# A change to a kernel

A Trainium2 kernel in raw Bass. Each change is traced through the code before it is run; then its result is given, and at the end why.

## The inputs

From the reference program:

~~~python
kernel_name = 'mk_adaln_d1_jaxref_r4_543b01'
~~~

The reference program's inputs, by name, type and shape:

~~~text
L0_attn_x: float32 [8, 512, 256]
L0_attn_norm_w: float32 [256]
L0_attn_W_in: float32 [256, 1024]
L0_attn_conv_w: float32 [512, 1, 4]
L0_attn_conv_b: float32 [512]
L0_attn_W_x: float32 [512, 96]
L0_attn_W_dt: float32 [64, 512]
L0_attn_b_dt: float32 [512]
L0_attn_A_log: float32 [512, 16]
L0_attn_D_skip: float32 [512]
L0_attn_W_out: float32 [512, 256]
L0_ffn_Wg: float32 [256, 8]
L0_ffn_gamma: float32 [8, 256]
L0_ffn_beta: float32 [8, 256]
L0_ffn_W1: float32 [8, 256, 1024]
L0_ffn_b1: float32 [8, 1024]
L0_ffn_W2: float32 [8, 1024, 256]
L0_ffn_b2: float32 [8, 256]
L0_c: float32 [8, 256]
L0_wmod: float32 [256, 1536]
~~~

## The kernel

This version passes the check below. Parts that the changes do not touch are left out, as marked.

~~~python
import concourse.bass as bass
from concourse import mybir
from contextlib import ExitStack
F32 = mybir.dt.float32
U32 = mybir.dt.uint32
I32 = mybir.dt.int32
ALU = mybir.AluOpType
ACT = mybir.ActivationFunctionType
AX = mybir.AxisListType
NB, L, D = 8, 512, 256
DIN, NS, R, K = 512, 16, 64, 4
E, F = 8, 1024
P = 128
NTOK = NB * L
CH = DIN // P
TI = L // P
DC = D // P
# ... lines 18 to 22 left out
PAD = K - 1
RING = 2 * CH
LN_EPS, FFN_EPS = 1e-5, 1e-6
P_LINKS, O_LINKS = 3, 17
def adaln_kernel(nc, x, norm_w, W_in, conv_w, conv_b, W_x, W_dt, b_dt, A_log, D_skip, W_out,
# ... lines 28 to 30 left out
    mod_d = dram("mod_d", (NB, 6 * D))
    b_d = dram("b_d", (NB, NS, L))
# ... lines 33 to 38 left out
    with ctx:
        def sb(name, shape, dt=F32, stack=ctx):
            return stack.enter_context(nc.sbuf_tensor(name, shape, dt))
        def sem(name):
            return ctx.enter_context(nc.semaphore(name))
        ident = sb("ident", [P, P])
# ... lines 45 to 48 left out
        psum = ctx.enter_context(nc.psum_tensor("psum", [P, 8, 512], F32))
        T = psum[:, 0:4, :]
        Q = psum[:, 4:8, :]
        stage_a(nc, ctx, sem, ident, oh, wts, T, Q, mod_d, b_d, h_d, xhat_d, base_d, slotx_d,
                x, norm_w, W_in, conv_w, conv_b, W_x, W_dt, b_dt, A_log, D_skip, W_out, Wg, cT, wmod)
        with ExitStack() as held:
# ... lines 55 to 61 left out
            stage_b(nc, sem, ident, oh, slots, tile_expert, psum, xhat_d, slotx_d,
                    w1_sb, w2_sb, b1_sb, b2_sb, gam, bet, W1, W2, b1, b2, gamma, beta, weights_in)
            stage_c(nc, sem, ident, tile_expert, psum, slotx_d, sloty_d, w1_sb, w2_sb, b1_sb, b2_sb, gam, bet)
        stage_d(nc, sem, slots, wts, mod_d, base_d, sloty_d, out)
def stage_a(nc, ctx, sem, ident, oh, wts, T, Q, mod_d, b_d, h_d, xhat_d, base_d, slotx_d,
            x, norm_w, W_in, conv_w, conv_b, W_x, W_dt, b_dt, A_log, D_skip, W_out, Wg, cT, wmod):
    with ExitStack() as own:
        def sb(name, shape, dt=F32):
            return own.enter_context(nc.sbuf_tensor(name, shape, dt))
        win = sb("win", [P, DC, 2 * DIN])
# ... lines 72 to 75 left out
        nw = sb("nw", [P, DC])
# ... lines 77 to 83 left out
        xin = sb("xin", [P, TI, D])
        hmod = sb("hmod", [P, TI, D])
        xres = sb("xres", [P, TI, D])
        hres = sb("hres", [P, TI, D])
        modp = sb("modp", [P, 2, D])
        modo = sb("modo", [P, 4, D])
        xn = sb("xn", [P, TI, D])
        xnT = sb("xnT", [P, DC, L])
        xipad = sb("xipad", [P, CH, PAD + L])
        xc = sb("xc", [P, 2, CH, L])
        sz = sb("sz", [P, 2, CH, L])
        xd = sb("xd", [XD, L])
        ct = sb("ct", [P, 2, TI, NS])
        dt = sb("dt", [P, 2, CH, L])
        u = sb("u", [P, 2, CH, L])
        brep = sb("brep", [P, 4, L])
        dA = sb("dA", [P, RING, L])
        dBu = sb("dBu", [P, RING, L])
        hs = sb("hs", [P, 2, CH, L])
        y = sb("y", [P, TI, DIN])
        gT = sb("gT", [P, CH, L])
# ... lines 105 to 111 stand in the diff
        tmp = sb("tmp", [P, 4, TI])
        ssq = sb("ssq", [P, TI])
        sc = sb("sc", [P, TI, E])
        top = sb("top", [P, TI, 8])
        tix = sb("tix", [P, TI, 8], U32)
        tif = sb("tif", [P, TI, 2])
        vd = sb("vd", [P, 4, TI])
        spare = sb("spare", [P, 1])
        eps = sb("eps", [P, 2, TI])
        cts = xn[:, 0, 0:DC * NB].rearrange("p (k b) -> p k b", k=DC)
        wmod_sb = hs[:, :, :, :].rearrange("p a c l -> p (a c l)")[:, 0:DC * 6 * D].rearrange("p (k n) -> p k n", k=DC)
        m8 = y[0:NB, :, :].rearrange("p a b -> p (a b)")[:, 0:6 * D]
        m8n = gT[0:NB, 0, 0:2 * D].rearrange("p (a d) -> p a d", a=2)
        zrow = dt[:, 0, :, :].rearrange("p c l -> p (c l)")
        s_w = sem("weights_loaded")
        s_ct = sem("c_loaded")
        s_id = sem("ident_steps")
        s_csilu = sem("c_silu")
        s_modps = sem("mod_ps")
        s_m8 = sem("mod_rows_copied")
        s_modr = sem("mod_rows_ready")
        s_modst = sem("mod_stored")
# ... lines 134 to 137 left out
        s_hst = sem("h_stored")
# ... lines 139 to 143 left out
        s_rms = sem("rms_rstd")
        s_xn = sem("xn_ready")
        s_xntp = sem("xnT_ps")
        s_xnt = sem("xnT_ready")
        s_xip = sem("xi_ps")
        s_xi = sem("xi_ready")
# ... lines 150 to 169 left out
        s_g = sem("skip_added")
        s_gate = sem("gated")
        s_op = sem("out_ps")
        s_x1 = sem("x1_ready")
        s_ln2r = sem("ln2_rstd")
        s_xf = sem("xf_ready")
        s_ln3r = sem("ln3_rstd")
        s_xh = sem("xhat_ready")
        s_xhst = sem("xhat_stored")
        s_xftp = sem("xfT_ps")
        s_xft = sem("xfT_ready")
        s_scp = sem("scores_ps")
        s_vd = sem("top_difference")
        s_ve = sem("top_exp")
        s_base = sem("base_ready")
        s_bast = sem("base_stored")
        s_act = sem("act_links")
        def after(eng, s, value):
            if not (isinstance(value, int) and value <= 0):
                eng.wait_ge(s, value)
        def immediate(eng):
# ... lines 191 to 201 stand in the diff
        def _(sp):
            sp.dma_start(cts, cT.rearrange("(k p) b -> p k b", p=P)).then_inc(s_ct, 16)
            sp.dma_start(wmod_sb, wmod.rearrange("(k p) n -> p k n", p=P)).then_inc(s_ct, 16)
            for dst, src in ((win[:, :, :], W_in.rearrange("(k p) n -> p k n", p=P)),
                             (wx[:, :, :], W_x.rearrange("(k p) n -> p k n", p=P)),
                             (wdt[:, :], W_dt), (wout[:, :, :], W_out.rearrange("(k p) n -> p k n", p=P)),
                             (wg[:, :, :], Wg.rearrange("(k p) n -> p k n", p=P)),
                             (nw[:, :], norm_w), (cw[:, :, :], conv_w), (cb[:, :], conv_b),
                             (bdt[:, :], b_dt), (dsk[:, :], D_skip), (aneg[:, :, :], A_log)):
                sp.dma_start(dst, src).then_inc(s_w, 16)
            sp.wait_ge(s_const, 1)
            zsrc = zrow.rearrange("p (a d) -> p a d", d=D)
            per = CH * L // D
            for k in range(NSLOT // per):
                sp.dma_start(slotx_d[k * per * P:(k + 1) * per * P, :].rearrange("(p a) d -> p a d", p=P),
                             zsrc).then_inc(s_zero, 16)
            sp.wait_ge(s_modr, 1)
            sp.dma_start(mod_d, m8).then_inc(s_modst, 16)
            sp.wait_ge(s_modst, 16)
            sp.wait_ge(s_zero, 16 * (NSLOT // per))
            def mod_rows(n, first, count, dst):
# ... lines 223 to 226 left out
            def load(n):
                immediate(sp)
                after(sp, s_h, n)
                sp.dma_start(xin[:, :, :], rows(x, n)).then_inc(s_pload, 16)
                sp.dma_start(**mod_rows(n, 0, 2, modp[:, :, :])).then_inc(s_pload, 16)
            def store_h(n):
                immediate(sp)
                sp.wait_ge(s_h, n + 1)
                sp.dma_start(rows(h_d, n), hmod[:, :, :]).then_inc(s_hst, 16)
            def load_o(n):
                immediate(sp)
                sp.wait_ge(s_hst, 16 * (n + 1))
                after(sp, s_base, n)
                sp.dma_start(**mod_rows(n, 2, 4, modo[:, :, :])).then_inc(s_oload, 16)
                sp.dma_start(xres[:, :, :], rows(x, n)).then_inc(s_oload, 16)
                sp.dma_start(hres[:, :, :], rows(h_d, n)).then_inc(s_oload, 16)
            def store_b(n):
                immediate(sp)
                sp.wait_ge(s_xd, n + 1)
                sp.dma_start(b_d[bass.ds(n, 1), :, :].rearrange("a s l -> (a s) l"), xd[R:R + NS, :]).then_inc(s_bst, 16)
            def load_brep(n, s):
                immediate(sp)
                if s == 0:
                    sp.wait_ge(s_bst, 16 * (n + 1))
                after(sp, s_dBu, n * UNITS + 4 * (s - 3))
                sp.dma_start(brep[:, s % 4, :], b_d[bass.ds(n, 1), s, :].to_broadcast([P, L])).then_inc(s_br[s % 4], 16)
            def store_xhat(n):
                immediate(sp)
                sp.wait_ge(s_xh, n + 1)
                sp.dma_start(rows(xhat_d, n), xh[:, :, :]).then_inc(s_xhst, 16)
            def store_base(n):
                immediate(sp)
                sp.wait_ge(s_base, n + 1)
                sp.dma_start(rows(base_d, n), x1[:, :, :]).then_inc(s_bast, 16)
# ... lines 261 to 276 stand in the diff
                        immediate(sp)
# ... lines 278 to 284 stand in the diff
                store_base(NB - 1)
                sp.wait_ge(s_xhst, 16 * NB)
                sp.wait_ge(s_bast, 16 * NB)
            sequences(sp, prologue, body, epilogue)
        @block.gpsimd
        def _(pool):
            pool.memset(zrow, 0.0)
            pool.memset(mhalf[:, :], -0.5)
            pool.memset(eps[:, 0, :], LN_EPS)
            pool.memset(eps[:, 1, :], FFN_EPS)
            pool.iota(iota8[:, :], [[1, E]], base=0, channel_multiplier=0, allow_small_or_imprecise_dtypes=True)
            pool.memset(xipad[:, :, 0:PAD], 0.0).then_inc(s_const, 1)
            pool.memset(ident[:, :], 0.0).then_inc(s_id, 1)
            pool.wait_ge(s_id, 1)
            pool.affine_select(out=ident[:, :], in_=ident[:, :], compare_op=ALU.not_equal, fill=1.0, base=0,
                               pattern=[[-1, P]], channel_multiplier=1).then_inc(s_id, 1)
            def ln1(n):
                pool.wait_ge(s_ln1, n + 1)
                rstd_p(n, 0, mv[:, 0, :, 1], eps[:, 0, :], s_ln1r)
            def rms(n):
                pool.wait_ge(s_sq, n + 1)
                rstd_p(n, 3, ssq[:, :], eps[:, 0, :], s_rms)
            pl, ol = sem("pool_links_p"), sem("pool_links_o")
            def rstd_on(s, count, which, src, add, ready):
                nc.gpsimd.tensor_tensor(tmp[:, which, :], src, add, ALU.add).then_inc(s, 1)
                pool.wait_ge(s, count)
                nc.gpsimd.tensor_tensor(rs[:, which, :], tmp[:, which, :], mhalf[:, :], ALU.pow).then_inc(ready, 1)
            def rstd_p(n, which, src, add, ready):
                rstd_on(pl, 2 * n + (1 if which == 0 else 2), which, src, add, ready)
            def gate(n, p):
                for c in range(CH):
                    pool.wait_ge(s_g, n * CH + c + 1)
                    nc.gpsimd.tensor_tensor(gT[:, c, :], gT[:, c, :], sz[:, p, c, :], ALU.mult).then_inc(s_gate, 1)
            def ln2(n):
                pool.wait_ge(s_x1, n + 1)
                rstd_on(ol, 2 * n + 1, 1, mv[:, 1, :, 1], eps[:, 0, :], s_ln2r)
            def ln3(n):
                pool.wait_ge(s_xf, n + 1)
                rstd_on(ol, 2 * n + 2, 2, mv[:, 2, :, 1], eps[:, 1, :], s_ln3r)
            def inputs(n, p, s):
                pool.wait_ge(s_br[s % 4], 16 * (n * (NS // 4) + s // 4 + 1))
                for c in range(CH):
                    i = s * CH + c
                    if s == 0:
                        pool.wait_ge(s_u, n * CH + c + 1)
# ... lines 330 to 350 stand in the diff
                ln3(NB - 1)
            sequences(pool, prologue, body, epilogue)
        @block.scalar
        def _(act):
            act.wait_ge(s_ct, 32)
            nc.scalar.activation(cts, cts, ACT.Silu).then_inc(s_csilu, 1)
            for j in range(3):
                act.wait_ge(s_modps, j + 1)
                nc.scalar.activation(m8[:, j * 512:(j + 1) * 512], Q[0:NB, j, :], ACT.Copy).then_inc(s_m8, 1)
            act.wait_ge(s_w, 16 * 11)
            nc.scalar.activation(aneg[:, :, :], aneg[:, :, :], ACT.Exp).then_inc(s_aexp, 1)
            act.wait_ge(s_aexp, 1)
            nc.scalar.activation(aneg[:, :, :], aneg[:, :, :], ACT.Copy, scale=-1.0).then_inc(s_aexp, 1)
# ... lines 364 to 369 stand in the diff
            def norm(n):
                act.wait_ge(s_rms, n + 1)
                for i in range(TI):
                    last = nc.scalar.activation(xn[:, i, :], hmod[:, i, :], ACT.Copy, scale=rs[:, 3, i:i + 1])
                last.then_inc(s_xn, 1)
# ... lines 375 to 386 stand in the diff
                    nc.scalar.activation(sz[:, p, c, :], Q[:, c, :], ACT.Silu).then_inc(s_z, 1)
                for c in range(CH):
                    act.wait_ge(s_tap, n * CH * K + CH * (K - 1) + c + 1)
                    nc.scalar.activation(xc[:, p, c, :], xc[:, p, c, :], ACT.Silu).then_inc(s_xc, 1)
            def xd_copy(n):
                act.wait_ge(s_xdp, n + 1)
                after(act, s_bst, 16 * n)
                nc.scalar.activation(xd[:, :], Q[0:XD, 0, :], ACT.Copy).then_inc(s_xd, 1)
            def c_copy(n, p):
                act.wait_ge(s_cp, n + 1)
                nc.scalar.activation(ct[:, p, :, :], Q[:, 1, 0:TI * XD].rearrange("p (i n) -> p i n", i=TI)[:, :, R + NS:XD],
                                     ACT.Copy).then_inc(s_c, 1)
            def softplus(n, p):
                for c in range(CH):
                    q = Q[:, (c + 2) % 4, :]
                    act.wait_ge(s_dtp, n * CH + c + 1)
                    nc.scalar.activation(u[:, p, c, :], q, ACT.Abs, bias=bdt[:, c:c + 1]).then_inc(s_act, 1)
                    nc.scalar.activation(dt[:, p, c, :], q, ACT.Relu, bias=bdt[:, c:c + 1])
                for c in range(CH):
                    act.wait_ge(s_act, n * 2 * CH + c + 1)
                    nc.scalar.activation(u[:, p, c, :], u[:, p, c, :], ACT.Exp, scale=-1.0).then_inc(s_act, 1)
                for c in range(CH):
                    act.wait_ge(s_act, n * 2 * CH + CH + c + 1)
                    nc.scalar.activation(u[:, p, c, :], u[:, p, c, :], ACT.Ln, bias=1.0).then_inc(s_sp, 1)
            def decays(n, p, s):
                for c in range(CH):
                    i = s * CH + c
                    if s == 0:
                        act.wait_ge(s_dt, n * CH + c + 1)
                    after(act, s_scan, n * UNITS + i - RING + 1)
                    nc.scalar.activation(dA[:, i % RING, :], dt[:, p, c, :], ACT.Exp,
                                         scale=aneg[:, c, s:s + 1]).then_inc(s_dA, 1)
            def scores_in(n):
                act.wait_ge(s_xftp, n + 1)
                for c in range(DC):
                    last = nc.scalar.activation(xfT[:, c, :], Q[:, 2 + c, :], ACT.Copy)
                last.then_inc(s_xft, 1)
            def top_exp(n):
                act.wait_ge(s_vd, n + 1)
                nc.scalar.activation(vd[:, 1, :], vd[:, 0, :], ACT.Exp).then_inc(s_ve, 1)
            def prologue():
# ... lines 428 to 458 stand in the diff
                top_exp(NB - 1)
            sequences(act, prologue, body, epilogue)
        @block.tensor
        def _(pe):
            pe.wait_ge(s_csilu, 1)
            for j in range(3):
                for k in range(DC):
                    last = nc.tensor.matmul(Q[0:NB, j, :], cts[:, k, :], wmod_sb[:, k, j * 512:(j + 1) * 512],
                                            start=(k == 0), stop=(k == DC - 1))
                last.then_inc(s_modps, 1)
# ... lines 469 to 491 stand in the diff
                    last.then_inc(s_zp, 1)
            def x_proj(n, p):
                pe.wait_ge(s_z, n * CH + CH)
                for c in range(CH):
                    pe.wait_ge(s_xc, n * CH + c + 1)
                    last = nc.tensor.matmul(Q[0:XD, 0, :], wx[:, c, :], xc[:, p, c, :],
                                            start=(c == 0), stop=(c == CH - 1))
                last.then_inc(s_xdp, 1)
                pe.wait_ge(s_xd, n + 1)
                for i in range(TI):
                    last = nc.tensor.transpose(Q[:, 1, i * XD:(i + 1) * XD], xd[:, i * P:(i + 1) * P], ident[0:XD, 0:XD])
                last.then_inc(s_cp, 1)
                for c in range(CH):
                    if c == 3:
                        pe.wait_ge(s_c, n + 1)
                    nc.tensor.matmul(Q[:, (c + 2) % 4, :], wdt[:, c * P:(c + 1) * P], xd[0:R, :],
                                     start=True, stop=True).then_inc(s_dtp, 1)
            def states(n, s):
                pe.wait_ge(s_scan, n * UNITS + CH * (s + 1))
                for i in range(TI):
                    after(pe, s_y, n * UNITS + TI * (s - 1) + i + 1)
                    for c in range(CH):
                        last = nc.tensor.transpose(T[:, i, c * P:(c + 1) * P], hs[:, s % 2, c, i * P:(i + 1) * P], ident[:, :])
                    last.then_inc(s_tr, 1)
            def y_t(n, projected):
                pe.wait_ge(s_y, (n + 1) * UNITS)
                pe.wait_ge(s_sp, projected * CH)
                for c in range(CH):
                    for i in range(TI):
                        last = nc.tensor.transpose(Q[:, c, i * P:(i + 1) * P], y[:, i, c * P:(c + 1) * P], ident[:, :])
                    last.then_inc(s_yT, 1)
            def out_proj(n):
                pe.wait_ge(s_gate, (n + 1) * CH)
                for i in range(TI):
                    for c in range(CH):
                        last = nc.tensor.matmul(Q[:, i // 2, (i % 2) * D:(i % 2 + 1) * D], gT[:, c, i * P:(i + 1) * P],
                                                wout[:, c, :], start=(c == 0), stop=(c == CH - 1))
                last.then_inc(s_op, 1)
            def xf_t(n):
                pe.wait_ge(s_xf, n + 1)
                for c in range(DC):
                    for i in range(TI):
                        last = nc.tensor.transpose(Q[:, 2 + c, i * P:(i + 1) * P], xf[:, i, c * P:(c + 1) * P], ident[:, :])
                last.then_inc(s_xftp, 1)
            def scores(n):
                pe.wait_ge(s_xft, n + 1)
                for i in range(TI):
                    for c in range(DC):
                        last = nc.tensor.matmul(Q[:, 2, i * E:(i + 1) * E], xfT[:, c, i * P:(i + 1) * P], wg[:, c, :],
# ... lines 541 to 568 stand in the diff
                out_proj(NB - 1)
                xf_t(NB - 1)
                scores(NB - 1)
            sequences(pe, prologue, body, epilogue)
        @block.vector
        def _(dve):
            own_p, own_o = sem("dve_links_p"), sem("dve_links_o")
            count = {"p": 0, "o": 0}
            def link(ins, kind, n):
                s, per = (own_p, P_LINKS) if kind == "p" else (own_o, O_LINKS)
                ins.then_inc(s, 1)
                count[kind] += 1
                dve.wait_ge(s, n * per + count[kind])
            def counted(p_links, o_links):
                assert count == {"p": p_links, "o": o_links}, count
                count["p"] = count["o"] = 0
            dve.wait_ge(s_m8, 3)
            m6 = m8.rearrange("p (m d) -> p m d", m=6)
            setup = sem("dve_setup")
            steps = [0]
            def then(ins):
                steps[0] += 1
                ins.then_inc(setup, 1)
                dve.wait_ge(setup, steps[0])
            for m in (1, 4):
                then(nc.vector.tensor_scalar(m6[:, m, :], m6[:, m, :], 1.0, None, ALU.add))
            for m in (2, 5):
                a, b = m8n[:, 0, :], m8n[:, 1, :]
                then(nc.vector.tensor_scalar(a, m6[:, m, :], -1.0, None, ALU.mult))
                then(nc.vector.tensor_tensor(a, a, m6[:, m, :], ALU.max))
                then(nc.vector.tensor_scalar(b, m6[:, m, :], 0.0, 2.0, ALU.is_ge, ALU.mult))
                then(nc.vector.tensor_scalar(b, b, -1.0, None, ALU.add))
                then(nc.vector.tensor_scalar(a, a, 0.25, None, ALU.max))
                then(nc.vector.tensor_tensor(m6[:, m, :], a, b, ALU.mult))
            nc.vector.tensor_copy(tif[0:1, 0, 0:1], m6[0:1, 0, 0:1]).then_inc(s_modr, 1)
            dve.wait_ge(s_const, 1)
            dve.wait_ge(s_w, 16 * 11)
            dve.wait_ge(s_modst, 16)
            dve.wait_ge(s_zero, 16 * (NSLOT // (CH * L // D)))
            def carrier():
                nc.vector.memset(spare[:, :], 0.0)
            def stats(kind, n, src, which, ready):
                for i in range(TI):
                    last = nc.vector.bn_stats(bs[:, i, :], src[:, i, :])
                link(last, kind, n)
                carrier()
                for i in range(TI):
                    last = nc.vector.bn_aggr(mv[:, which, i, :], bs[:, i, :])
                if ready is not None:
                    last.then_inc(ready, 1)
                return last
            def normalise(dst, src, which):
                for i in range(TI):
                    last = nc.vector.tensor_scalar(dst[:, i, :], src[:, i, :], mv[:, which, i, 0:1], rs[:, which, i:i + 1],
                                                   ALU.subtract, ALU.mult)
                return last
            def rows(m):
                return m.unsqueeze(1).to_broadcast([P, TI, D])
            def p_stats(n):
                dve.wait_ge(s_pload, 32 * (n + 1))
                stats("p", n, xin, 0, s_ln1)
            def p_mod(n):
                h = hmod[:, :, :]
                dve.wait_ge(s_ln1r, n + 1)
                after(dve, s_hst, 16 * n)
                link(normalise(h, xin, 0), "p", n)
                link(nc.vector.tensor_tensor(h, h, rows(modp[:, 1, :]), ALU.mult), "p", n)
                nc.vector.tensor_tensor(h, h, rows(modp[:, 0, :]), ALU.add).then_inc(s_h, 1)
            def conv(n, p, taps):
                for k in taps:
                    for c in range(CH):
                        src = xipad[:, c, k:k + L]
                        dst = xc[:, p, c, :]
                        if k == 0:
                            dve.wait_ge(s_xi, n * CH + c + 1)
                            ins = nc.vector.tensor_scalar(dst, src, cw[:, c, 0:1], cb[:, c:c + 1], ALU.mult, ALU.add)
                        else:
                            dve.wait_ge(s_tap, n * CH * K + CH * (k - 1) + c + 1)
                            ins = nc.vector.scalar_tensor_tensor(dst, src, cw[:, c, k:k + 1], dst, ALU.mult, ALU.add)
                        ins.then_inc(s_tap, 1)
            def dt_u(n, p):
                for c in range(CH):
                    dve.wait_ge(s_sp, n * CH + c + 1)
                    nc.vector.tensor_tensor(dt[:, p, c, :], dt[:, p, c, :], u[:, p, c, :], ALU.add).then_inc(s_dt, 1)
                for c in range(CH):
                    dve.wait_ge(s_dt, n * CH + c + 1)
                    nc.vector.tensor_tensor(u[:, p, c, :], dt[:, p, c, :], xc[:, p, c, :], ALU.mult).then_inc(s_u, 1)
            def scan(n, s, c):
                i = s * CH + c
                if c == 0 and s >= 2:
                    dve.wait_ge(s_tr, n * UNITS + TI * (s - 1))
                elif c == 0:
                    after(dve, s_tr, (n - 1) * UNITS + TI * (NS - 1 + s))
# ... lines 662 to 665 left out
            def add_y(n, p, s, i):
                dve.wait_ge(s_tr, n * UNITS + TI * s + i + 1)
                c_s = ct[:, p, i, s:s + 1]
                if s == 0:
                    after(dve, s_yT, n * CH)
# ... lines 671 to 675 left out
            def o_skip(n, p):
                for c in range(CH):
                    dve.wait_ge(s_yT, n * CH + c + 1)
                    nc.vector.scalar_tensor_tensor(gT[:, c, :], xc[:, p, c, :], dsk[:, c:c + 1], Q[:, c, :],
                                                   ALU.mult, ALU.add).then_inc(s_g, 1)
            def o_resid(n):
                dve.wait_ge(s_op, n + 1)
                dve.wait_ge(s_oload, 48 * (n + 1))
                o = Q[:, 0:2, :].rearrange("p b (i d) -> p (b i) d", d=D)
                after(dve, s_bast, 16 * n)
                link(nc.vector.tensor_tensor(x1[:, :, :], hres[:, :, :], o, ALU.add), "o", n)
                link(nc.vector.tensor_tensor(x1[:, :, :], x1[:, :, :], rows(modo[:, 0, :]), ALU.mult), "o", n)
                link(nc.vector.tensor_tensor(x1[:, :, :], x1[:, :, :], xres[:, :, :], ALU.add), "o", n)
                stats("o", n, x1, 1, s_x1)
# ... lines 690 to 695 left out
            def o_xhat(n):
                dve.wait_ge(s_ln3r, n + 1)
                after(dve, s_xhst, 16 * n)
                normalise(xh, xf, 2).then_inc(s_xh, 1)
            def o_top(n):
                dve.wait_ge(s_scp, n + 1)
                link(nc.vector.tensor_copy(sc[:, :, :], Q[:, 2, 0:TI * E].rearrange("p (i e) -> p i e", i=TI)), "o", n)
# ... lines 703 to 706 left out
                carrier()
                for i in range(TI):
                    last = nc.vector.max_index(tix[:, i, :], top[:, i, :], sc[:, i, :])
                nc.vector.tensor_tensor(vd[:, 0, :], top[:, :, 1], top[:, :, 0], ALU.subtract).then_inc(s_vd, 1)
                link(last, "o", n)
                link(nc.vector.tensor_copy(tif[:, :, :], tix[:, :, 0:2]), "o", n)
                for k in range(2):
                    nc.vector.tensor_tensor(oh[:, k, bass.ds(n * TI, TI), :], iota8[:, :].unsqueeze(1).to_broadcast([P, TI, E]),
                                            tif[:, :, k].unsqueeze(2).to_broadcast([P, TI, E]), ALU.is_equal)
            def o_base(n):
                dve.wait_ge(s_ve, n + 1)
                w1, w2 = wts[:, 0, bass.ds(n * TI, TI)], wts[:, 1, bass.ds(n * TI, TI)]
                link(nc.vector.tensor_scalar(vd[:, 2, :], vd[:, 1, :], 1.0, None, ALU.add), "o", n)
                link(nc.vector.reciprocal(vd[:, 2, :], vd[:, 2, :]), "o", n)
                link(nc.vector.tensor_tensor(vd[:, 1, :], vd[:, 1, :], vd[:, 2, :], ALU.mult), "o", n)
                nc.vector.tensor_copy(w1, vd[:, 2, :])
                nc.vector.tensor_copy(w2, vd[:, 1, :])
                link(nc.vector.tensor_tensor(vd[:, 3, :], vd[:, 1, :], vd[:, 2, :], ALU.add), "o", n)
                for i in range(TI):
                    last = nc.vector.scalar_tensor_tensor(xf[:, i, :], xf[:, i, :], vd[:, 3, i:i + 1], modo[:, 3, :],
                                                          ALU.mult, ALU.mult)
# ... lines 728 to 739 stand in the diff
                for s in range(NS):
                    if has_o and s == 0:
                        o_skip(n - 1, 1 - p)
                    for c in range(CH):
                        if s + 1 < NS:
                            scan(n, s + 1, c)
# ... lines 746 to 770 stand in the diff
                o_mod(NB - 1)
                o_xhat(NB - 1)
                o_top(NB - 1)
                o_base(NB - 1)
            sequences(dve, prologue, body, epilogue)
def stage_b(nc, sem, ident, oh, slots, tile_expert, psum, xhat_d, slotx_d,
            w1_sb, w2_sb, b1_sb, b2_sb, gam, bet, W1, W2, b1, b2, gamma, beta, s_wts):
    with ExitStack() as own:
        def sb(name, shape, dt=F32):
            return own.enter_context(nc.sbuf_tensor(name, shape, dt))
        before = sb("before", [P, P])
        ones = sb("ones", [P, P])
        thr = sb("thr", [P, NT])
        jrow = sb("jrow", [P, NSLOT])
        mask = sb("mask", [P, NT, E])
        tot = sb("tot", [P, E, NT])
        incl = sb("incl", [P, E, NT])
        full = sb("full", [P, E, NT])
        ptiles = sb("ptiles", [P, E])
        tend = sb("tend", [P, E])
        tfirst = sb("tfirst", [P, E])
# ... lines 792 to 805 left out
        def load_expert(eng, e):
            eng.dma_start(w1_sb[:, e * DC:(e + 1) * DC, :], W1[e].rearrange("(k p) f -> p k f", p=P)).then_inc(s_wts, 16)
            eng.dma_start(w2_sb[:, e * FC:(e + 1) * FC, :], W2[e].rearrange("(k p) d -> p k d", p=P)).then_inc(s_wts, 16)
# ... lines 809 to 882 left out
def stage_c(nc, sem, ident, tile_expert, psum, slotx_d, sloty_d, w1_sb, w2_sb, b1_sb, b2_sb, gam, bet):
    XR, YR = 4, 4
    with ExitStack() as own:
        def sb(name, shape, dt=F32):
            return own.enter_context(nc.sbuf_tensor(name, shape, dt))
# ... lines 888 to 908 left out
        def after(eng, s, value):
            if not (isinstance(value, int) and value <= 0):
                eng.wait_ge(s, value)
        def tiles(eng, body):
            for r in range(TURN):
                body(r, r, 0)
            with eng.Fori(1, NSLOT // TURN) as group:
                for r in range(TURN):
                    body(group * TURN + r, r, group)
        @block.sync
        def _(sp):
            def step(j, r, group):
                after(sp, s_xtp, j - XR + 1)
# ... lines 922 to 941 left out
        def _(pe):
            def transpose_x(j, r, group):
                pe.wait_ge(s_x[r], (group + 1) * 16)
                after(pe, s_xt, j)
                for k in range(DC):
                    last = nc.tensor.transpose(X_PS[:, k, :], xg[:, r, k * P:(k + 1) * P], ident[:, :])
                last.then_inc(s_xtp, 1)
            def first(j, r, e):
                pe.wait_ge(s_xt, j + 1)
                after(pe, s_hb, j)
# ... lines 952 to 957 left out
            def second(j, r, e):
                pe.wait_ge(s_ht, j + 1)
                after(pe, s_ys, j - 1)
# ... lines 961 to 965 left out
            def transpose_h(j):
                pe.wait_ge(s_hb, j + 1)
                after(pe, s_ht, j)
                for k in range(FC):
                    last = nc.tensor.transpose(HT_PS[:, k // 4, (k % 4) * P:(k % 4 + 1) * P], hb[:, k * P:(k + 1) * P], ident[:, :])
# ... lines 971 to 981 left out
            with pe.Fori(1, NSLOT // TURN) as group:
# ... lines 983 to 993 left out
        def _(dve):
            def x_in(j, r, e):
                dve.wait_ge(s_xtp, j + 1)
                after(dve, s_hp, j - 1)
# ... lines 998 to 1001 left out
            def h_in(j, e):
                dve.wait_ge(s_hp, j + 1)
                after(dve, s_htp, j)
                nc.vector.tensor_tensor(hb[:, :], H_PS.rearrange("p b f -> p (b f)"),
                                        b1_sb[:, bass.ds(e, 1), :].rearrange("p a f -> p (a f)"), ALU.add).then_inc(s_hb, 1)
            def y_in(j, r, e, group):
                dve.wait_ge(s_yp, j + 1)
                after(dve, s_st[r], 16 * group)
# ... lines 1010 to 1020 left out
            def turn(group):
# ... lines 1022 to 1029 left out
            turn(1)
            with dve.Fori(2, NSLOT // TURN) as group:
                turn(group)
            y_in(NSLOT - 1, TURN - 1, expert(NSLOT - 1), NSLOT // TURN - 1)
def stage_d(nc, sem, slots, wts, mod_d, base_d, sloty_d, out):
    with ExitStack() as own:
        def sb(name, shape, dt=F32):
            return own.enter_context(nc.sbuf_tensor(name, shape, dt))
        BUF = 4
        gb = sb("gb", [P, NB, D])
# ... lines 1040 to 1044 left out
        s_g = [sem(f"y12_gathered{i}") for i in range(BUF)]
# ... lines 1046 to 1052 left out
        def _(sp):
            for n in range(NB):
                sp.dma_start(gb[:, n, :], mod_d[n:n + 1, 5 * D:6 * D].to_broadcast([P, D])).then_inc(s_gb, 16)
            for n in range(NB):
# ... lines 1057 to 1060 left out
        def _(pool):
            for n in range(NB):
                if n >= BUF:
                    pool.wait_ge(s_res, n - BUF + 1)
                for i in range(TI):
                    for k in range(2):
                        t = n * TI + i
                        pool.indirect_dma_start(y12[:, n % BUF, k, i, :], None, sloty_d,
                                                bass.IndirectOffsetOnAxis(ap=slots[:, k, t:t + 1], axis=0)
                                                ).then_inc(s_g[n % BUF], 16)
        @block.vector
        def _(dve):
# ... lines 1073 to 1077 left out
            dve.wait_ge(s_gb, 16 * NB)
            for n in range(NB):
                b = n % BUF
                dve.wait_ge(s_g[b], 16 * 2 * TI * (n // BUF + 1))
# ... lines 1082 to 1096 left out
        def _(act):
            for n in range(NB):
                act.wait_ge(s_res, n + 1)
                act.dma_start(rows(out, n), res[:, n % BUF, :, :]).then_inc(s_out[n % BUF], 16)
            for b in range(BUF):
                act.wait_ge(s_out[b], 16 * (NB // BUF))
def kernel(**inputs):
# ... lines 1104 to 1107 left out
    def columns(v, chunks):
        return v.reshape(-1, chunks, P).transpose(2, 0, 1).reshape(P, -1)
# ... lines 1110 to 1138 left out
    return r.results[0]["out"].reshape(NB, L, D)
~~~

## The check

Each version is built for the chip and then run in the instruction-level simulator with its race detector on. The run must end, and the outputs must be finite and agree with the reference within bounds. A version can fail by a data race, a semaphore race, a deadlock, NaN or inf, wrong values, a read of memory that it has not written, or a refusal by the build. The simulator fills memory that was never written with NaN and refuses most reads of bytes that still belong to an earlier tile.

## Change 1, to the kernel above

~~~diff
--- before.py
+++ after.py
@@ -105,7 +105,7 @@
         xfT = gT
         x1 = sb("x1", [P, TI, D])
         xf = sb("xf", [P, TI, D])
-        xh = xin
+        xh = hres
         bs = sb("bs", [P, TI, 6])
         mv = sb("mv", [P, 3, TI, 2])
         rs = sb("rs", [P, 4, TI])
@@ -191,11 +191,13 @@
             eng.wait_ge(s_id, 2)
         def sequences(eng, prologue, body, epilogue):
             prologue()
-            body(0, 0, False, True)
-            with eng.Fori(0, (NB - 2) // 2) as turn:
-                body(2 * turn + 1, 1, True, True)
-                body(2 * turn + 2, 0, True, True)
-            body(NB - 1, 1, True, False)
+            body(0, 0, False, True, True)
+            with eng.Fori(0, (NB - 4) // 2) as turn:
+                body(2 * turn + 1, 1, True, True, True)
+                body(2 * turn + 2, 0, True, True, True)
+            body(NB - 3, 1, True, True, True)
+            body(NB - 2, 0, True, True, False)
+            body(NB - 1, 1, True, False, False)
             epilogue()
         block = own.enter_context(nc.Block())
         @block.sync
@@ -261,16 +263,18 @@
             def prologue():
                 load(0)
                 store_h(0)
+                load(1)
+                store_h(1)
                 store_b(0)
-            def body(n, p, has_o, has_p):
-                if has_p:
-                    load(n + 1)
+            def body(n, p, has_o, has_p, has_r):
                 for s in range(NS):
                     load_brep(n, s)
                     if not has_o and s == 1:
                         load_o(n)
-                    if has_p and s == 4:
-                        store_h(n + 1)
+                    if has_r and s == 3:
+                        load(n + 2)
+                    if has_r and s == 9:
+                        store_h(n + 2)
                     if has_o and s == 8:
                         store_xhat(n - 1)
                     if has_o and s == 11:
@@ -278,7 +282,7 @@
                         sp.wait_ge(s_xhst, 16 * n)
                         store_base(n - 1)
                         load_o(n)
-                    if has_p and s == 15:
+                    if has_p and s == 13:
                         store_b(n + 1)
             def epilogue():
                 store_xhat(NB - 1)
@@ -330,21 +334,22 @@
                     after(pool, s_scan, n * UNITS + i - RING + 1)
                     nc.gpsimd.tensor_tensor(dBu[:, i % RING, :], u[:, p, c, :], brep[:, s % 4, :], ALU.mult).then_inc(s_dBu, 1)
             def prologue():
-                ln1(0)
-                rms(0)
-            def body(n, p, has_o, has_p):
+                for n in range(2):
+                    ln1(n)
+                    rms(n)
+            def body(n, p, has_o, has_p, has_r):
                 for s in range(NS):
                     inputs(n, p, s)
                     if has_o and s == 1:
                         gate(n - 1, 1 - p)
-                    if has_p and s == 2:
-                        ln1(n + 1)
                     if has_o and s == 4:
                         ln2(n - 1)
-                    if has_p and s == 5:
-                        rms(n + 1)
                     if has_o and s == 6:
                         ln3(n - 1)
+                    if has_r and s == 8:
+                        ln1(n + 2)
+                    if has_r and s == 11:
+                        rms(n + 2)
             def epilogue():
                 gate(NB - 1, 1)
                 ln2(NB - 1)
@@ -364,6 +369,7 @@
             act.wait_ge(s_aexp, 2)
             def squares(n):
                 act.wait_ge(s_h, n + 1)
+                after(act, s_xntp, n)
                 for i in range(TI):
                     last = nc.scalar.activation(xn[:, i, :], hmod[:, i, :], ACT.Square, scale=float(D) ** -0.5, accum_out=ssq[:, i:i + 1])
                 last.then_inc(s_sq, 1)
@@ -375,12 +381,12 @@
             def norm_t(n):
                 act.wait_ge(s_xntp, n + 1)
                 for c in range(DC):
-                    last = nc.scalar.activation(xnT[:, c, :], Q[:, c, :], ACT.Copy, scale=nw[:, c:c + 1])
+                    last = nc.scalar.activation(xnT[:, c, :], Q[:, 2 + c, :], ACT.Copy, scale=nw[:, c:c + 1])
                 last.then_inc(s_xnt, 1)
             def conv_in(n, chunks):
                 for c in chunks:
                     act.wait_ge(s_xip, n * CH + c + 1)
-                    nc.scalar.activation(xipad[:, c, PAD:], Q[:, c, :], ACT.Copy).then_inc(s_xi, 1)
+                    nc.scalar.activation(xipad[:, c, PAD:], Q[:, (c + 2) % 4, :], ACT.Copy).then_inc(s_xi, 1)
             def silus(n, p):
                 for c in range(CH):
                     act.wait_ge(s_zp, n * CH + c + 1)
@@ -428,31 +434,34 @@
                 squares(0)
                 norm(0)
                 norm_t(0)
+                squares(1)
+                norm(1)
                 conv_in(0, range(CH))
                 silus(0, 0)
                 xd_copy(0)
                 c_copy(0, 0)
                 softplus(0, 0)
-            def body(n, p, has_o, has_p):
+            def body(n, p, has_o, has_p, has_r):
                 for s in range(NS):
                     decays(n, p, s)
-                    if has_p and s == 4:
-                        squares(n + 1)
-                    if has_p and s == 5:
-                        norm(n + 1)
-                    if has_o and s == 6:
+                    if has_p and s == 3:
+                        norm_t(n + 1)
+                    if has_p and s in (5, 6):
+                        conv_in(n + 1, (0, 1) if s == 5 else (2, 3))
+                    if has_o and s == 7:
                         scores_in(n - 1)
-                    if has_p and s == 7:
-                        norm_t(n + 1)
-                    if has_p and s in (8, 9):
-                        conv_in(n + 1, (0, 1) if s == 8 else (2, 3))
                     if has_o and s == 9:
                         top_exp(n - 1)
+                    if has_r and s == 10:
+                        squares(n + 2)
+                    if has_p and s == 11:
+                        silus(n + 1, 1 - p)
+                    if has_r and s == 12:
+                        norm(n + 2)
                     if has_p and s == 12:
-                        silus(n + 1, 1 - p)
-                    if has_p and s == 13:
                         xd_copy(n + 1)
                         c_copy(n + 1, 1 - p)
+                    if has_p and s == 13:
                         softplus(n + 1, 1 - p)
             def epilogue():
                 scores_in(NB - 1)
@@ -469,23 +478,23 @@
             pe.wait_ge(s_id, 2)
             pe.wait_ge(s_w, 16 * 11)
             pe.wait_ge(s_m8, 3)
-            def norm_t(n):
+            def norm_t(n, skipped):
                 pe.wait_ge(s_xn, n + 1)
+                after(pe, s_g, skipped * CH)
                 for c in range(DC):
                     for i in range(TI):
-                        last = nc.tensor.transpose(Q[:, c, i * P:(i + 1) * P], xn[:, i, c * P:(c + 1) * P], ident[:, :])
+                        last = nc.tensor.transpose(Q[:, 2 + c, i * P:(i + 1) * P], xn[:, i, c * P:(c + 1) * P], ident[:, :])
                 last.then_inc(s_xntp, 1)
-            def in_proj_x(n, chunks, scored):
+            def in_proj_x(n, chunks):
                 pe.wait_ge(s_xnt, n + 1)
-                after(pe, s_vd, scored)
                 for c in chunks:
                     for k in range(DC):
-                        last = nc.tensor.matmul(Q[:, c, :], win[:, k, c * P:(c + 1) * P], xnT[:, k, :],
+                        last = nc.tensor.matmul(Q[:, (c + 2) % 4, :], win[:, k, c * P:(c + 1) * P], xnT[:, k, :],
                                                 start=(k == 0), stop=(k == DC - 1))
                     last.then_inc(s_xip, 1)
             def in_proj_z(n, chunks):
                 for c in chunks:
-                    pe.wait_ge(s_xi, n * CH + c + 1)
+                    pe.wait_ge(s_xi, n * CH + (c + 2) % 4 + 1)
                     for k in range(DC):
                         last = nc.tensor.matmul(Q[:, c, :], win[:, k, DIN + c * P:DIN + (c + 1) * P], xnT[:, k, :],
                                                 start=(k == 0), stop=(k == DC - 1))
@@ -541,28 +550,35 @@
                                                 start=(c == 0), stop=(c == DC - 1))
                 last.then_inc(s_scp, 1)
             def prologue():
-                norm_t(0)
-                in_proj_x(0, range(CH), 0)
+                norm_t(0, 0)
+                in_proj_x(0, range(CH))
                 in_proj_z(0, range(CH))
                 x_proj(0, 0)
-            def body(n, p, has_o, has_p):
+            def body(n, p, has_o, has_p, has_r):
                 if has_o:
                     y_t(n - 1, n + 1)
                 for s in range(NS):
                     states(n, s)
                     if has_o and s == 1:
                         out_proj(n - 1)
+                    if has_p and s == 2:
+                        norm_t(n + 1, n)
+                    if has_p and s == 3:
+                        in_proj_x(n + 1, (0, 1))
+                    if has_p and s == 4:
+                        after(pe, s_x1, n)
+                        in_proj_x(n + 1, (2, 3))
                     if has_o and s == 5:
+                        after(pe, s_xi, (n + 1) * CH + 2 if has_p else 0)
                         xf_t(n - 1)
                     if has_p and s == 6:
-                        norm_t(n + 1)
-                    if has_o and s == 6:
+                        in_proj_z(n + 1, (0, 1))
+                    if has_o and s == 7:
                         scores(n - 1)
-                    if has_p and s in (7, 8):
-                        in_proj_x(n + 1, (0, 1) if s == 7 else (2, 3), n)
-                    if has_p and s in (9, 10):
-                        in_proj_z(n + 1, (0, 1) if s == 9 else (2, 3))
-                    if has_p and s == 12:
+                    if has_p and s == 8:
+                        after(pe, s_vd, n)
+                        in_proj_z(n + 1, (2, 3))
+                    if has_p and s == 11:
                         x_proj(n + 1, 1 - p)
             def epilogue():
                 y_t(NB - 1, NB)
@@ -728,12 +744,13 @@
                 link(last, "o", n)
                 nc.vector.tensor_tensor(x1[:, :, :], x1[:, :, :], xf[:, :, :], ALU.add).then_inc(s_base, 1)
             def prologue():
-                p_stats(0)
-                p_mod(0)
+                for n in range(2):
+                    p_stats(n)
+                    p_mod(n)
+                    counted(P_LINKS, 0)
                 conv(0, 0, range(K))
                 dt_u(0, 0)
-                counted(P_LINKS, 0)
-            def body(n, p, has_o, has_p):
+            def body(n, p, has_o, has_p, has_r):
                 if not has_o:
                     for c in range(CH):
                         scan(n, 0, c)
@@ -746,25 +763,25 @@
                         elif has_p:
                             scan(n + 1, 0, c)
                         add_y(n, p, s, c)
-                    if has_p and s == 1:
-                        p_stats(n + 1)
                     if has_o and s == 2:
                         o_resid(n - 1)
-                    if has_p and s == 3:
-                        p_mod(n + 1)
                     if has_o and s == 4:
                         o_mod(n - 1)
+                    if has_r and s == 5:
+                        p_stats(n + 2)
                     if has_o and s == 6:
                         o_xhat(n - 1)
+                    if has_r and s == 7:
+                        p_mod(n + 2)
                     if has_o and s == 7:
                         o_top(n - 1)
-                    if has_p and s in (9, 10, 11):
-                        conv(n + 1, 1 - p, {9: (0,), 10: (1, 2), 11: (3,)}[s])
+                    if has_p and s in (6, 8, 9):
+                        conv(n + 1, 1 - p, {6: (0,), 8: (1, 2), 9: (3,)}[s])
                     if has_o and s == 9:
                         o_base(n - 1)
-                    if has_p and s == 14:
+                    if has_p and s == 13:
                         dt_u(n + 1, 1 - p)
-                counted(P_LINKS * has_p, O_LINKS * has_o)
+                counted(P_LINKS * has_r, O_LINKS * has_o)
             def epilogue():
                 o_skip(NB - 1, 1)
                 o_resid(NB - 1)
~~~

### Trace

1. The hunks, in order.
 - `xh = hres`: the xhat buffer moves from `xin` to `hres`.
 - `sequences`: bodies 0; Fori with turns 0 and 1 (n = 1..4); then 5, 6, 7. `has_r` means block n+2 exists.
 - SP: load(1) and store_h(1) join the prologue; load(n+2) at s 3, store_h(n+2) at s 9, store_b(n+1) at s 13.
 - Pool: ln1 and rms for blocks 0 and 1 in the prologue; ln1(n+2) at s 8, rms(n+2) at s 11.
 - ACT: squares gains an `s_xntp` wait; norm_t reads Q[2+c]; conv_in reads Q[(c+2)%4]; squares(1) and norm(1) join the prologue; the body is rescheduled.
 - PE: norm_t and in_proj_x use the same new banks; new waits on s_g, s_x1, s_xi, s_vd.
 - DVE: p_stats and p_mod for 0 and 1 in the prologue; n+2 in the body; conv at 6, 8, 9; dt_u at 13.

2. `xh = hres`. Does a load overwrite xhat before its store? load_o(n) comes at s 11 after `sp.wait_ge(s_xhst, 16 * n)`, which is the completion of store_xhat(n-1). o_xhat(n-1) writes after o_resid(n-1) read hres, in one DVE stream with `link` waits between. That resid waited `s_oload, 48 * (n + 1)` in its own index, so the load had landed. For block 0, load_o(0) is issued in body 0 at s 1. Closed.

3. `xin` and `modp` with load(n+2). The wait is `after(sp, s_h, n)` in its own index, so load(2) waits s_h >= 2, meaning p_mod(1) has finished both reads. load(1) waits s_h >= 1. xhat no longer lives in xin. Closed.

4. Counts. Prologue: each of n = 0, 1 makes one stats link and two p_mod links, 3 = P_LINKS, and `counted(P_LINKS, 0)` resets each time. Waits are 1..3 and 4..6 on own_p. In body n the links use index n+2, so n = 0 waits 7..9. Bodies 6 and 7 have has_r False and count 0. Pool link: 2n+1, 2n+2 for n = 0, 1, then 5, 6. Closed.

5. Q banks in body n >= 1. y_t fills Q0..3 and o_skip reads them.
 - s 2: norm_t writes Q2, Q3 after s_g >= 4n, which is o_skip(n-1) complete. out_proj holds Q0, Q1.
 - s 3: in_proj_x chunks 0, 1 go to Q2, Q3 after s_xnt, so ACT has copied them out.
 - s 4: chunks 2, 3 go to Q0, Q1 after s_x1 >= n, so o_resid has read them.
 - s 5: xf_t takes Q2, Q3 after s_xi >= 4(n+1)+2.
 - s 6: z chunks 0, 1 wait s_xi for 3 and 4, the chunks held in Q0 and Q1.
 - s 7: scores into Q2 after s_xft.
 - s 8: z chunks 2, 3 after s_vd >= n, later than the copy of Q2.
 - s 11: x_proj after all s_z.
 Closed, for collisions too.

6. Is there a cycle? DVE p_mod(n+2) at s 7 waits for pool ln1 at s 8, which follows inputs(n, 8). That needs at most scan unit 28, scan step 6, issued by DVE at s 5. load_brep(8) precedes store_xhat on SP. Closed. ACT norm at s 12 waits on rms at pool s 11, which waits on squares at ACT s 10, which waits on p_mod at s 7 and on norm_t at PE s 2. Closed. DVE s 13 runs scan(14) before dt_u; decays(14) follows softplus on ACT, which waits only on s_dtp from PE s 11. PE x_proj waits s_xc from ACT s 11 and s_xd, s_c from ACT s 12. SP store_b at s 13 waits s_xd from ACT s 12. No cycle appears.

7. xn and rs. squares(n+2) overwrites xn after s_xntp >= n+2, the transposes of block n+1. rms(1) overwrites rs[:, 3] only after s_sq >= 2, and squares(1) itself waited s_xntp >= 1, which follows norm(0). Closed.

8. hmod: single buffer. Writer: p_mod on DVE. Readers: store_h (DMA), squares and norm (ACT). Body case: p_mod(n+2) at s 7 against norm(n+1), which ACT issued in the previous body or the prologue. DVE scans in body n consume decays(n) through s_dA, later on ACT's strict FIFO. The printed chain supports order there, though the scan's lines are left out.

9. Prologue case: does anything hold p_mod(1) back until norm(0) has read hmod? p_mod(1) waits:
 - `dve.wait_ge(s_ln1r, n + 1)`, that is >= 2;
 - `after(dve, s_hst, 16 * n)`, that is 16, the completion of store_h(0).
 The pool's order is ln1(0), rms(0), ln1(1). rms(0) waits s_sq >= 1, so squares(0) has read hmod. Then rms(0) increments s_rms to 1, and the pool goes to ln1(1), waiting s_ln1 >= 2. That comes from p_stats(1), which needs s_pload >= 64, and load(1) needs s_h >= 1, not norm(0).
 norm(0) starts on `act.wait_ge(s_rms, n + 1)` = 1 and reads `hmod[:, i, :]` four times. Its only increment is s_xn. The waiter on s_xn is PE norm_t(0), which raises s_xntp, on which ACT norm_t and squares(1) wait.

10. Could that chain reach DVE before p_mod(1)? DVE's waits up to there are s_m8, setup, s_const, s_w, s_modst, s_zero, s_pload, s_ln1r, s_hst and own_p. s_ln1r = 2 carries squares(0), not norm(0), because rms(1), whose s_sq >= 2 would carry it, comes after ln1(1) on the pool. store_h(0) waits s_h, which does not carry norm(0) either. The first DVE wait carrying norm(0) is s_xi in conv(0), after p_mod(1). So once s_rms is 1, norm(0)'s reads of hmod and the writes by `normalise(h, xin, 0)` for block 1 are unordered. The Trainium skill's overview says engines run in parallel and synchronise only through semaphores, and unsynced access to the same memory is a hazard. Before the change p_mod(1) sat in body 0 at s 3, behind decays, so the prologue fusion opens this.

11. Ranking. Banks, counts, the hres alias and wait cycles close on the printed lines. The missing order between ACT norm(0) and DVE p_mod(1) on hmod is structural, on every schedule, and lies in the prologue, before any output. Timing might often let norm(0) finish first, so values could be right, but the race detector should report the unordered pair. The forecast is a data race on hmod.

Verdict before the run: it fails with a data race (chance of passing: 7 in 100).

### Result

The version failed with a data race.

~~~text
RaceCondition: Single-core race (core 0)
WRITE(hmod) without proper synchronization with prior op READ(hmod) which is Activation instruction #11, but this WRITE is only synchronized with Activation instructions through #10.
Prior Instruction I-2185 : ACT Activation wait:S[rms_rstd]>=1 out=[dt.float32@xn_set:[[1024, 128], [1, 256]]] in=[dt.float32@hmod_set:[[1024, 128], [1, 256]], 0, dt.float32@rs_set+12:[[16, 128], [1, 1]], 0] func=ActivationFunctionType.Copy 
Current Instruction I-6811 : DVE TensorScalarPtr wait:S[h_stored]>=16 out=[dt.float32@hmod_set:[[1024, 128], [1, 256]]] in=[dt.float32@xin_set:[[1024, 128], [1, 256]], dt.float32@mv_set:[[24, 128], [1, 1]], dt.float32@rs_set:[[16, 128], [1, 1]]] op0=AluOpType.subtract reverse0=False op1=AluOpType.mult reverse1=False apply_transpose=False is_tensor_scalar_addr=False is_scalar_tensor_tensor=False is_tensor_tensor_scan=False negate_second_output=False 
~~~

## Trying a fix

Steps 9 and 10 found this fault: I-6811, waiting `h_stored` >= 16, is `p_mod(1)`'s first `normalise`; I-2185, waiting `rms_rstd` >= 1, is `norm(0)`, Activation #11. DVE is ordered only through #10. `p_mod` must wait for `s_xn`.

~~~diff
--- before.py
+++ after.py
@@ -648,4 +648,5 @@
                 dve.wait_ge(s_ln1r, n + 1)
                 after(dve, s_hst, 16 * n)
+                after(dve, s_xn, n)
                 link(normalise(h, xin, 0), "p", n)
                 link(nc.vector.tensor_tensor(h, h, rows(modp[:, 1, :]), ALU.mult), "p", n)
~~~

`p_mod(1)` now waits for `s_xn` >= 1, raised by the last read of `norm(0)`; `norm(0)` needs only block 0, so no cycle arises. In body n the wait is n + 2, met by `norm(n + 1)` from the previous body or the prologue. Counts, links and space stay the same. The remaining risk is a second fault behind this early race, likely in a left-out line; the printed bank and buffer orders otherwise close. Chance of passing: 88 in 100.

The patched version failed with a data race.

~~~text
RaceCondition: Single-core race (core 0)
WRITE(bs) without proper synchronization with prior op READ(bs) which is DVE instruction #308, but this WRITE is only synchronized with DVE instructions through #306.
Prior Instruction I-7610 : DVE BNStatsAggregate out=[dt.float32@mv_set+16:[[24, 128], [1, 2]]] in=[dt.float32@bs_set:[[24, 128], [1, 6]]] 
Current Instruction I-7652 : DVE BNStats wait:S[x_and_modp_loaded]>=R[DVE_tmp_7649] out=[dt.float32@bs_set:[[24, 128], [1, 6]]] in=[dt.float32@xin_set:[[1024, 128], [1, 256]]] 
~~~

### A second try, on top of the first

The first try's cause was right: the `hmod` race is gone, and a second race that it hid now shows. I-7610 (#308) is a `bn_aggr` into `mv` at element 16, so `which` 2 at i = 0: likely the stats of `o_mod`, called at s 4. I-7652 is the first `bn_stats` of `p_stats`, which change 1 moved to s 5. DVE is ordered only through #306, which fits the `link` wait on the last `bn_stats`; `carrier` would be #307. `add_y` at s 5 awaits transposes of scans issued before `o_mod`, so it carries no aggregate. Every other `stats` call follows `link` waits issued after the previous one. `p_stats` must wait for the aggregates. Pool's `ln3` reads `mv[:, 2, :, 1]` on `s_xf` alone, so `s_xf` covers them; its count in body n is n, which is `p_stats`' own index less 2.

~~~diff
--- before.py
+++ after.py
@@ -643,4 +643,5 @@
             def p_stats(n):
                 dve.wait_ge(s_pload, 32 * (n + 1))
+                after(dve, s_xf, n - 2)
                 stats("p", n, xin, 0, s_ln1)
             def p_mod(n):
~~~

The wait asks for 1 to 5 in bodies 1 to 5, counts that `o_mod(n - 1)` has already issued on DVE, so it cannot deadlock. For blocks 0, 1 and 2 the value is at most 0 and `after` skips it. No link count or buffer changes. That `s_xf` sits on or after the last aggregate rests on `ln3`, since its line is left out. A third race in a rescheduled body remains possible, though the printed orders close. Chance of passing: 86 in 100.

The patched version passed the check.

The run confirms both causes: with `s_xn` and `s_xf` waited for, the check passes. The patched version was not run on a chip. The `s_xn` wait cures the `hmod` fault. The `s_xf` wait gives the check the order that it asks for on `bs`; the two accesses are both on DVE's in-order queue, with the scans and `add_y` calls of s 5 between them, so it may do no more than quiet the check. In the bodies the `s_xn` wait repeats an order that `s_xi` already gives. "Every other `stats` call follows `link` waits" holds for `o_mod` only by left-out lines, as does where `s_xf` is raised. The first try's "the printed bank and buffer orders otherwise close" was false: `stats`, which uses `bs`, and the new place of `p_stats` are printed, though the `stats` call inside `o_mod` is not.

## Why change 1 failed

The rule for `hmod` comes from the message and the skill's overview: engines run in parallel, and unsynced access to the same memory is a real hazard. In the original kernel p_mod(1) came in body 0, after conv(0) had waited on `s_xi`, which ACT raises after norm(0). A chip is exposed too: norm(0) could read block 1's values. Whether timing would show it is not run.

The second message gives the rule for `bs`: program order on DVE does not satisfy the check, so a write over a buffer that an earlier DVE instruction reads needs a wait that carries that read or an explicit drain between them. Before the change p_stats(n+1) stood at s 1, a body after the last `stats` call of o_mod, with the `link` waits of o_top and o_base in between. This run does not show whether a chip would go wrong on that pair.

The trace in hindsight. The forecast was right, and steps 9 and 10 decided it.

The trace missed the second fault. Step 4 counts the links, but no step asks what each new neighbour on DVE shares. With p_stats(n+2) at s 5 right behind o_mod(n-1) at s 4, both use `bs`, and step 11's list of what closes leaves that buffer out.

Step 1 lists `s_vd` among the new waits of PE, but the kernel before the change already had it, as `after(pe, s_vd, scored)` in in_proj_x; the change moves it ahead of in_proj_z for chunks 2 and 3. The bank findings do not depend on that.

Step 6 has a false word: softplus "waits only on s_dtp". It also waits `act.wait_ge(s_act, n * 2 * CH + c + 1)` and the later `CH + c + 1` form. ACT raises both itself, so the no-cycle finding stands.

Step 8 rested on left-out scan lines without need. Printed lines close the body case: conv(n+1) at s 6 waits on `s_xi`, which ACT raises after norm(n+1), before p_mod(n+2) at s 7.

The patched version keeps the banks, the `hres` alias and the new schedule, and it passed, which agrees with the bank, count and cycle findings.

To carry over. When a change pulls the next block's write of a single buffer ahead of other work, check for each reader of that buffer, on the writer's own engine too, that some wait before the write (or, for a reader on the writer's own engine, an explicit drain) carries that reader's completion, by its own increment or by one ordered after it, because a wait carrying an earlier instruction of the same reading engine is not enough.
